# A change to a kernel

A Trainium2 kernel in raw Bass. Each change is traced through the code before it is run; then its result is given, and at the end why.

## The inputs

From the reference program:

~~~python
kernel_name = 'mk_gnn_resnorm_d4_gnn_r32_793c2e'
~~~

The reference program's inputs, by name, type and shape:

~~~text
x: float32 [3125, 256]
src: int32 [53125]
dst: int32 [53125]
edge_attr_32: float32 [53125, 32]
edge_type_3: int32 [53125]
edge_type_8: int32 [53125]
node_type_4: int32 [3125]
L0_gnn_k_linears: float32 [4, 256, 256]
L0_gnn_q_linears: float32 [4, 256, 256]
L0_gnn_v_linears: float32 [4, 256, 256]
L0_gnn_a_linears: float32 [4, 256, 256]
L0_gnn_relation_att: float32 [8, 4, 64, 64]
L0_gnn_relation_msg: float32 [8, 4, 64, 64]
L0_gnn_relation_pri: float32 [8, 4]
L0_gnn_skip: float32 [4]
L1_gnn_W_gc: float32 [256, 256]
L1_gnn_b_gc: float32 [256]
L1_gnn_W_res: float32 [256, 256]
L1_gnn_b_res: float32 [256]
L1_gnn_Wg: float32 [256, 64]
L1_gnn_bg: float32 [64]
L1_gnn_w1: float32 [64, 256, 512]
L1_gnn_b1: float32 [64, 512]
L1_gnn_w2: float32 [64, 512, 256]
L1_gnn_b2: float32 [64, 256]
L1_gnn_gamma: float32 [256]
L1_gnn_beta: float32 [256]
L2_gnn_W: float32 [256, 256]
L2_gnn_b: float32 [256]
L2_gnn_bn_w: float32 [256]
L2_gnn_bn_b: float32 [256]
L3_gnn_weights: float32 [3, 3, 256, 256]
L3_gnn_roots: float32 [3, 256, 256]
L3_gnn_biases: float32 [3, 256]
L3_gnn_edge_w: float32 [32, 256]
L3_gnn_edge_b: float32 [256]
~~~

## The kernel

This version passes the check below. Parts that the changes do not touch are left out, as marked.

~~~python
from contextlib import ExitStack
import concourse.bass as bass
from concourse import mybir
F32 = mybir.dt.float32
BF16 = mybir.dt.bfloat16
I32 = mybir.dt.int32
ALU = mybir.AluOpType
ACT = mybir.ActivationFunctionType
AX = mybir.AxisListType.X
N, E, D = 3125, 53125, 256
P = 125
NODE_TILES = N // P
EDGE_TILES = E // P
RING = 10
SLOTS = -(-(EDGE_TILES + NODE_TILES - 1) // RING) * RING
ROUNDS = SLOTS // RING
# ... lines 17 to 28 stand in the diff
SLOT_C, SLOT_P = 5, SLOTS // 5
BIG = 1e30
LN_EPS = 1e-5
def ds(i, n):
    return bass.ds(i, n)
class Chain:
    def __init__(self, eng, sem):
        self.eng, self.sem, self.base, self.n = eng, sem, 0, 0
    def at(self, base):
        self.base, self.n = base, 0
    def __call__(self, ins):
        self.n += 1
        ins.then_inc(self.sem, 1)
        self.eng.wait_ge(self.sem, self.base + self.n)
# ... lines 43 to 47 left out
    with eng.Fori(1, NODE_TILES // 2) as k:
        body(2 * k + 1, 1, k)
        body(2 * k + 2, 0, k + 1)
def by_slots(eng, body, slots=SLOTS):
    body(0, 0)
    with eng.Fori(1, slots // RING - 1) as i:
        body(i * RING, i)
    body(slots - RING, slots // RING - 1)
def before_end(s, r, ahead, slots=SLOTS):
    return not isinstance(s, int) or s + r + ahead < slots
def col(table, s, n=1):
    return table[:, s:s + n] if isinstance(s, int) else table[:, ds(s, n)]
# ... lines 60 to 71 stand in the diff
                do = Chain(v, dve)
                do(v.memset(c.ones[:, :], 1.0))
                v.wait_ge(made, 2)
                do(v.tensor_copy(c.iota[:, :], iota_i[:, :]))
                do(v.tensor_copy(c.part[:, :], part_i[:, :]))
                do(v.tensor_scalar(c.ident[:, :], c.iota[:, 0:128], c.part[:, :], None, ALU.is_equal))
                do(v.tensor_copy(c.ident16[:, :], c.ident[:, :]))
                do(v.tensor_scalar(c.below[:, :], c.iota[:, 0:128], c.part[:, :], None, ALU.is_gt))
def slot_tables(nc, c):
    with ExitStack() as ctx:
        def sb(name, shape, dt=F32):
            return ctx.enter_context(nc.sbuf_tensor(name, shape, dt))
# ... lines 84 to 98 left out
        load, pool_done, dve = c.sem("edge_loads"), c.sem("slot_iotas"), c.sem("slot_chain")
        blank, ask, mm_done, picked = (c.sem(n) for n in ("neighbours_blank", "table_asked", "table_mm", "picked"))
# ... lines 101 to 104 left out
        with nc.Block() as block:
# ... lines 106 to 123 left out
            def _(pool):
                pool.iota(slot_i[:, :], [[1, WSLOTS]], base=0, channel_multiplier=0).then_inc(pool_done, 1)
                pool.iota(row_i[:, :], [[JP, JC]], base=0, channel_multiplier=1).then_inc(pool_done, 1)
                pool.iota(border_i[:, :], [[1, WINS]], base=0, channel_multiplier=0).then_inc(pool_done, 1)
            @block.vector
            def _(v):
# ... lines 130 to 142 left out
                for turn, (width, tiles, slots, tables) in enumerate(kinds):
# ... lines 144 to 146 left out
                    v.sem_inc(ask, 1)
# ... lines 148 to 151 left out
                    v.sem_inc(ask, 1)
# ... lines 153 to 158 left out
                    v.sem_inc(ask, 1)
# ... lines 160 to 202 left out
                    v.sem_inc(ask, 1)
# ... lines 204 to 220 left out
def project(nc, c):
    with ExitStack() as ctx:
        def sb(name, shape, dt=F32):
            return ctx.enter_context(nc.sbuf_tensor(name, shape, dt))
# ... lines 225 to 231 left out
        load, cleared, dve, xm_ready, proj, proj_out, rel_mm, rel_act, rel_dve, rel_w = (
            c.sem(n) for n in ("proj_loads", "rel_cleared", "proj_chain", "masked_x", "projected", "proj_copied",
                               "related", "related_by_act", "related_by_dve", "rel_weights"))
        stored = [c.sem("kv_stored0"), c.sem("kv_stored1")]
        with nc.Block() as block:
            @block.sync
            def _(sp):
# ... lines 239 to 249 left out
                def body(t, b, uses):
                    sp.wait_ge(rel_act, 4 * t + 4)
                    sp.wait_ge(rel_dve, 4 * t + 4)
                    for k, table in enumerate((c.key_table, c.msg_table)):
                        to = table.rearrange("(r n) d -> n r d", r=RELS)
                        to = to[t * P:(t + 1) * P] if isinstance(t, int) else to[ds(t * P, P)]
                        sp.dma_start(to, stage[:, b, :, k * D:(k + 1) * D]).then_inc(stored[b], 16)
                by_tiles(sp, body)
                sp.wait_ge(stored[0], 32 * 13)
                sp.wait_ge(stored[1], 32 * 12)
            @block.vector
            def _(v):
# ... lines 262 to 270 left out
                v.sem_inc(rel_w, 1)
                def body(t, b, uses):
# ... lines 273 to 280 left out
                    for r in range(1, RELS, 2):
                        v.wait_ge(rel_mm, RELS * t + r + 1)
                        if r == 1 and known(t, 2):
                            v.wait_ge(stored[b], 32 * uses)
# ... lines 285 to 287 left out
            def _(a):
                def body(t, b, uses):
                    a.wait_ge(proj, t + 1)
                    tile = slice(t, t + 1) if isinstance(t, int) else ds(t, 1)
                    a.copy(c.nodes_b[:, tile, :], c.ps[0][0:P, 0:D].unsqueeze(1)).then_inc(proj_out, 1)
# ... lines 293 to 297 left out
                    for r in range(0, RELS, 2):
                        a.wait_ge(rel_mm, RELS * t + r + 1)
                        if r == 0 and known(t, 2):
                            a.wait_ge(stored[b], 32 * uses)
                        a.copy(stage[:, b, r, :], c.ps[3 + r % 4][0:P, :]).then_inc(rel_act, 1)
                by_tiles(a, body)
            @block.tensor
            def _(pe):
                def body(t, b, uses):
# ... lines 307 to 309 left out
                    steps = [(y, k) for y in range(NTYPES) for k in range(KC)]
# ... lines 311 to 333 left out
def gather_rows(pool, rows, ring, ring_used, copied, table, filled, let_go, slots=SLOTS):
    def body(s, i):
        for r in range(RING):
            if r % GROUP == 0:
                pool.wait_ge(copied, RING // GROUP * i + r // GROUP + 1)
                pool.sem_inc(let_go, 1)
            if known(s, 1):
                pool.wait_ge(ring_used, s + r - RING + 1)
                pool.sem_inc(let_go, 1)
            pool.indirect_dma_start(ring[:, r, :], None, table,
                                    bass.IndirectOffsetOnAxis(rows[:, r:r + 1], 0)).then_inc(filled[r], 16)
    by_slots(pool, body, slots)
def copy_rows(a, s, i, r, table, rows, filled, copied):
    if known(s, 1):
# ... lines 348 to 353 stand in the diff
            copy_rows(a, s, i, r, table, rows, filled, copied)
    by_slots(a, body, slots)
def one_hot(v, c, hot, s, r, hot_ready, key=None, columns=P, ahead=0):
    v.tensor_scalar(hot[:, (r + ahead) % RING, :], c.iota[0:P, 0:columns],
                    col(c.dloc if key is None else key, s + r + ahead), None, ALU.is_equal).then_inc(hot_ready, 1)
def attention_scores(nc, c):
    with ExitStack() as ctx:
        def sb(name, shape, dt=F32):
            return ctx.enter_context(nc.sbuf_tensor(name, shape, dt))
        keys = sb("keys", [P, RING, D])
        rows = sb("rows_a", [P, RING], I32)
        hot = sb("hot16", [P, RING, P], BF16)
        hot_t = sb("hot_t", [P, 2, P])
        prod = sb("prod", [P, BUFS, D])
        filled = [c.sem(f"keys_in{r}") for r in range(RING)]
        copied, let_go, hot_ready, turned, hot_t_ready, q_ready, prod_done, scored = (
            c.sem(n) for n in ("rows_copied_a", "pool_seen_a", "hot_ready_a", "turned_a", "hot_t_ready", "q_ready",
                               "prod_done", "scored"))
        with nc.Block() as block:
            @block.gpsimd
            def _(pool):
                gather_rows(pool, rows, keys, prod_done, copied, c.key_table, filled, let_go)
            @block.scalar
            def _(a):
                def body(s, i):
                    for r in range(RING):
                        if r % GROUP == 0:
                            copy_rows(a, s, i, r, c.kv_idx, rows, filled, copied)
                        a.wait_ge(turned, s + r + 1)
                        if known(s, 1) or r >= 2:
                            a.wait_ge(q_ready, s + r - 1)
                        a.copy(hot_t[:, r % 2, :], c.ps[r % 2][:, :].bitcast(BF16)[0:P, 0:P]).then_inc(hot_t_ready, 1)
                by_slots(a, body)
            @block.tensor
            def _(pe):
                def turn(s, r, ahead=0):
                    n = r + ahead
                    pe.wait_ge(hot_ready, s + n + 1)
# ... lines 392 to 395 left out
                def body(s, i):
                    for r in range(RING):
                        t = pe.value_load(col(c.tile_row, s + r), min_val=0, max_val=NODE_TILES - 1)
                        pe.wait_ge(hot_t_ready, s + r + 1)
                        if known(s, 1) or r >= BUFS:
                            pe.wait_ge(prod_done, s + r - BUFS + 1)
# ... lines 402 to 410 left out
            def _(v):
                def score(s, r):
                    v.wait_ge(prod_done, s + r + 1)
# ... lines 414 to 417 left out
                def body(s, i):
                    for r in range(RING):
                        v.wait_ge(q_ready, s + r + 1)
                        v.wait_ge(filled[r], 16 * (i + 1))
                        if known(s, 1) or r >= BUFS:
                            v.wait_ge(scored, s + r - BUFS + 1)
                        v.tensor_tensor(prod[:, r % BUFS, :], keys[:, r, :], c.ps[2 + r % BUFS][0:P, 0:D],
                                        ALU.mult).then_inc(prod_done, 1)
# ... lines 426 to 431 left out
def segment_softmax(nc, c):
    with ExitStack() as ctx:
        def sb(name, shape, dt=F32):
            return ctx.enter_context(nc.sbuf_tensor(name, shape, dt))
        CH = HEADS * SCAN_C
# ... lines 437 to 441 left out
        row = sb("row", [1, 2, CH])
        carry_row = sb("carry_row", [1, CH + 2])
        carry = sb("carry", [CH, 1])
        dve, pe_s, mm_done, out_t, dma_o, dma_i, ready = (
            c.sem(n) for n in ("softmax_chain", "softmax_turned", "softmax_mm", "seq_copied", "seq_stored",
                               "seq_loaded", "seq_ready"))
        n_turn = (HEADS + 2) * SLOT_C
        with nc.Block() as block:
            @block.vector
            def _(v):
# ... lines 452 to 456 left out
                v.sem_inc(ready, 1)
# ... lines 458 to 461 left out
                def scan(src, out, flags, step, at_last):
# ... lines 463 to 466 left out
                    v.sem_inc(ready, 1)
# ... lines 468 to 472 left out
                    mid = carry_row[0:1, 1:CH + 1]
                    do(v.tensor_tensor_scan(mid[:, ::step], row[0:1, 1, ::step], row[0:1, 0, ::step], -BIG,
                                            ALU.add, ALU.max))
                    v.sem_inc(ready, 1)
# ... lines 477 to 482 left out
                v.sem_inc(ready, 1)
                for n in range(HEADS * SLOT_C):
# ... lines 485 to 487 left out
                    v.tensor_tensor(at, at, c.ps[n % 8][0:P, 0:SLOT_P], ALU.subtract).then_inc(out_t, 1)
# ... lines 489 to 535 left out
            def _(a):
                a.wait_ge(out_t, n_turn + HEADS * SLOT_C)
                a.activation(c.edge_cols[:, :, 0:HEADS], c.score[:, :, :], ACT.Exp).then_inc(dma_o, 1)
# ... lines 539 to 543 left out
    to = to_of(t)
    v.tensor_tensor(to, to, part, ALU.add).then_inc(added, 1)
def weighted_messages(nc, c):
    W = D + EXTRA
    LAG = 2
    with ExitStack() as ctx:
        def sb(name, shape, dt=F32):
            return ctx.enter_context(nc.sbuf_tensor(name, shape, dt))
        got = sb("got_b", [P, RING, D])
        rows = sb("rows_b", [P, RING], I32)
        hot = sb("hot_b", [P, RING, P])
        msg = sb("msg_b", [P, BUFS, D])
        filled = [c.sem(f"msgs_in{r}") for r in range(RING)]
        copied, let_go, hot_ready, weighted, summed, added = (
            c.sem(n) for n in ("rows_copied_b", "pool_seen_b", "hot_ready_b", "weighted", "summed_b", "added_b"))
        clear = c.sem("acc_clear_b")
        with nc.Block() as block:
            @block.gpsimd
            def _(pool):
                gather_rows(pool, rows, got, weighted, copied, c.msg_table, filled, let_go)
            @block.scalar
            def _(a):
                copy_all_rows(a, c.kv_idx, rows, filled, copied)
# ... lines 567 to 607 left out
def attention_output(nc, c):
    with ExitStack() as ctx:
        def sb(name, shape, dt=F32):
            return ctx.enter_context(nc.sbuf_tensor(name, shape, dt))
# ... lines 612 to 618 left out
        load, dve, act_s, agg_ready, turned, masked, mixed, out_done = (
            c.sem(n) for n in ("att_loads", "att_chain", "att_act", "agg_ready", "agg_turned", "agg_masked",
                               "agg_mixed", "att_out"))
        with nc.Block() as block:
            @block.sync
            def _(sp):
                sp.dma_start(wa[:, :, :, :], c.wa.rearrange("t (c p) o -> p t c o", p=128)).then_inc(load, 16)
                sp.dma_start(skip[:, :], c.skip.partition_broadcast(P)).then_inc(load, 16)
                sp.dma_start(ntype_i[:, :], c.node_type_cols).then_inc(load, 16)
                sp.dma_start(c.nodes[:, :, :], c.x.rearrange("(t p) d -> p t d", p=P)).then_inc(load, 16)
            @block.scalar
            def _(a):
                a.wait_ge(load, 64)
                a.activation(gate_e[:, :], skip[:, :], ACT.Exp, scale=-1.0).then_inc(act_s, 1)
                a.wait_ge(dve, 2)
                a.activation(c.rdeg[:, :], c.cnt[:, :, 0], ACT.Sqrt).then_inc(act_s, 1)
# ... lines 635 to 674 left out
            def _(pe):
                pe.wait_ge(load, 64)
                def body(t, b, uses):
# ... lines 678 to 687 left out
                    steps = [(y, k) for y in range(NTYPES) for k in range(KC)]
# ... lines 689 to 693 left out
def row_norm(nc, c, name, src, to_dram, scale=None, final=False):
    with ExitStack() as ctx:
        def sb(n, shape, dt=F32):
            return ctx.enter_context(nc.sbuf_tensor(name + n, shape, dt))
        parts, mv = sb("_parts", [P, 2, 6]), sb("_mv", [P, 2, 2])
        mean, rstd = sb("_mean", [P, NODE_TILES]), sb("_rstd", [P, NODE_TILES])
        chain, seen, act_s, rows, stored = (c.sem(name + n) for n in ("_chain", "_seen", "_sqrt", "_rows", "_stored"))
        scaled = sb("_scaled", [P, NODE_TILES, D]) if scale is not None else c.nodes
# ... lines 702 to 728 left out
            def _(a):
                a.wait_ge(chain, 4 * NODE_TILES + 1)
                a.activation(rstd[:, :], rstd[:, :], ACT.Sqrt).then_inc(act_s, 1)
            @block.sync
            def _(sp):
                sp.wait_ge(rows, NODE_TILES * (1 if scale is None else 2))
                sp.dma_start(to_dram.rearrange("(t p) d -> p t d", p=P), scaled[:, :, :]).then_inc(stored, 16)
                sp.wait_ge(stored, 16)
EXPERTS, HIDDEN, TOPK, CAP = 64, 512, 2, 1024
# ... lines 738 to 740 left out
WRING = 4
# ... lines 742 to 748 left out
def out_degrees(nc, c):
    G = 5
    with ExitStack() as ctx:
        def sb(name, shape, dt=F32):
            return ctx.enter_context(nc.sbuf_tensor(name, shape, dt))
        src_i, lo, hi = sb("src_i", [P, EDGE_TILES], I32), sb("src_lo", [P, EDGE_TILES]), sb("src_hi", [P, EDGE_TILES])
        hot_lo, hot_hi = sb("hot_lo", [P, 2, G, P], BF16), sb("hot_hi", [P, 2, G, NODE_TILES], BF16)
        load, chain, hot_ready, counted, act_s = (
# ... lines 757 to 759 left out
            def _(sp):
                sp.dma_start(src_i[:, :], c.src.rearrange("(p k) -> p k", p=P)).then_inc(load, 16)
# ... lines 762 to 786 left out
            def _(a):
                a.wait_ge(chain, NODE_TILES + 3)
                a.activation(c.rout[:, :], c.rout[:, :], ACT.Sqrt).then_inc(act_s, 1)
            @block.tensor
            def _(pe):
                last = EDGE_TILES // G - 1
                def body(g, b, uses):
                    pe.wait_ge(hot_ready, 2 * g + 2)
                    for k in range(G):
                        mm = pe.matmul(c.ps[0][0:P, 0:NODE_TILES], hot_lo[:, b, k, :], hot_hi[:, b, k, :],
                                       start=(isinstance(g, int) and g == 0 and k == 0), stop=True,
                                       skip_group_check=True)
                    mm.then_inc(counted, 1)
                by_ring(pe, body, EDGE_TILES // G, 2)
def graph_sum(nc, c, name, table, acc):
    with ExitStack() as ctx:
        def sb(n, shape, dt=F32):
            return ctx.enter_context(nc.sbuf_tensor(name + n, shape, dt))
        got = sb("_got", [P, RING, D])
        rows = sb("_rows", [P, RING], I32)
        hot = sb("_hot", [P, RING, P])
        filled = [c.sem(f"{name}_in{r}") for r in range(RING)]
        copied, let_go, hot_ready, summed, added, clear = (
            c.sem(name + n) for n in ("_rows_copied", "_pool_seen", "_hot_ready", "_summed", "_added", "_clear"))
        with nc.Block() as block:
            @block.gpsimd
            def _(pool):
                gather_rows(pool, rows, got, summed, copied, table, filled, let_go)
            @block.scalar
            def _(a):
                copy_all_rows(a, c.src_idx, rows, filled, copied)
# ... lines 818 to 845 left out
def conv_and_router(nc, c, acc, x1, logits):
    with ExitStack() as ctx:
        def sb(name, shape, dt=F32):
            return ctx.enter_context(nc.sbuf_tensor(name, shape, dt))
# ... lines 850 to 856 left out
        load, chain, cat_ready, turned, t_ready, conv, x1_ready, x1_turned, x1_t_ready, routed, log_ready = (
            c.sem(n) for n in ("conv_loads", "conv_chain", "conv_cat_ready", "conv_turned", "conv_t_ready", "conv_done",
                               "x1_ready", "x1_turned", "x1_t_ready", "routed", "logits_ready"))
        copied = c.sem("conv_copied")
        with nc.Block() as block:
            @block.sync
            def _(sp):
                for k, a in enumerate((c.W_gc, c.W_res)):
                    sp.dma_start(w[:, k], a.rearrange("(c p) o -> p c o", p=128)).then_inc(load, 16)
                sp.dma_start(wg[:, :, :], c.Wg.rearrange("(c p) o -> p c o", p=128)).then_inc(load, 16)
                sp.dma_start(bias[:, :], c.b_gc.partition_broadcast(P)).then_inc(load, 16)
                sp.dma_start(bias2[:, :], c.b_res.partition_broadcast(P)).then_inc(load, 16)
                sp.dma_start(bg[:, :], c.bg.partition_broadcast(P)).then_inc(load, 16)
# ... lines 870 to 939 left out
def route(nc, c, x1, logits):
    with ExitStack() as ctx:
        def sb(name, shape, dt=F32):
            return ctx.enter_context(nc.sbuf_tensor(name, shape, dt))
        T, X = NODE_TILES, EXPERTS
# ... lines 945 to 947 left out
        both, before, work, run = sb("both", wide), sb("before", wide), sb("work", wide), sb("run", [P, T + 1, X])
        val = [sb("val0", [P, T]), sb("val1", [P, T])]
        idx, base, total = sb("idx", [P, T]), sb("base", [P, X]), sb("total", [P, X])
# ... lines 951 to 978 left out
            def _(a):
                a.wait_ge(run_ready, 1)
                a.activation(gap[:, :], gap[:, :], ACT.Exp).then_inc(act_s, 1)
                def body(t, b, uses):
                    a.wait_ge(pe_s, t + 1)
                    a.copy(flat(before[:, tile_at(t), :]), c.ps[b][0:P, 0:X]).then_inc(pfx, 1)
                by_tiles(a, body)
# ... lines 986 to 1058 left out
def experts(nc, c):
    with ExitStack() as ctx:
        def sb(name, shape, dt=F32):
            return ctx.enter_context(nc.sbuf_tensor(name, shape, dt))
# ... lines 1063 to 1069 left out
        loaded = [c.sem(f"weights_in{b}") for b in range(WRING)]
        turned, xt_ready, up, act_s, down, kept, mask_s, clear, stored, seen = (
            c.sem(n) for n in ("rows_turned", "rows_t_ready", "up_done", "gelu_done", "down_done", "rows_kept",
                               "row_mask_ready", "rows_clear", "expert_rows_stored", "expert_seen"))
        with nc.Block() as block:
            @block.sync
            def _(sp):
# ... lines 1077 to 1088 left out
                sp.dma_start(c.expert_table.rearrange("(j p) d -> p j d", p=P), y[:, :, :]).then_inc(stored, 16)
                sp.wait_ge(stored, 16)
            @block.tensor
            def _(pe):
# ... lines 1093 to 1100 left out
                def body(s, b, uses):
                    pe.wait_ge(loaded[b], 80 * (uses + 1))
# ... lines 1103 to 1121 left out
            def _(a):
                def body(s, b, uses):
                    a.wait_ge(up, s + 1)
                    if known(s, 2):
                        a.wait_ge(down, s - 1)
                    for m in range(HC):
                        a.activation(h[:, b % 2, m, :], c.ps[2 + b % 2][:, m * P:(m + 1) * P], ACT.Gelu,
                                     bias=b1[:, b, m:m + 1]).then_inc(act_s, 1)
                by_ring(a, body, STEPS, WRING)
            @block.vector
            def _(v):
                v.memset(y[:, :, :], 0.0).then_inc(clear, 1)
                v.wait_ge(clear, 1)
# ... lines 1135 to 1154 left out
def combine(nc, c, x1):
    with nc.sbuf_tensor("chosen0", [P, NODE_TILES, D], F32) as y0, nc.sbuf_tensor("chosen1", [P, NODE_TILES, D], F32) as y1:
        G = 5
        got = [c.sem(f"chosen_in{g}") for g in range(NODE_TILES // G)]
        added = c.sem("chosen_added")
        with nc.Block() as block:
            @block.gpsimd
            def _(pool):
                for t in range(NODE_TILES):
                    for k, y in enumerate((y0, y1)):
                        pool.indirect_dma_start(y[:, t, :], None, c.expert_table,
                                                bass.IndirectOffsetOnAxis(c.pos[k][:, t:t + 1], 0)).then_inc(got[t // G], 16)
            @block.vector
            def _(v):
                for t in range(NODE_TILES):
                    if t % G == 0:
                        v.wait_ge(got[t // G], 16 * G * TOPK)
                    for k, y in enumerate((y0, y1)):
                        if t or k:
                            v.wait_ge(added, 2 * t + k)
                        v.scalar_tensor_tensor(out=x1[:, t, :], in0=y[:, t, :], scalar=c.gate[k][:, t:t + 1],
                                               in1=x1[:, t, :], op0=ALU.mult, op1=ALU.add).then_inc(added, 1)
def batch_norm(nc, c, name, y, gamma, beta):
    with ExitStack() as ctx:
        def sb(n, shape, dt=F32):
            return ctx.enter_context(nc.sbuf_tensor(name + n, shape, dt))
        g, be = sb("_gamma", [P, D]), sb("_beta", [P, D])
        mean, rstd = sb("_mean", [P, D]), sb("_rstd", [P, D])
        sq = sb("_sq", [P, NODE_TILES, D])
        load, chain, mm, act_s = (c.sem(name + n) for n in ("_loads", "_chain", "_sums", "_act"))
# ... lines 1185 to 1189 left out
            def _(sp):
                sp.dma_start(g[:, :], gamma.partition_broadcast(P)).then_inc(load, 16)
                sp.dma_start(be[:, :], beta.partition_broadcast(P)).then_inc(load, 16)
            @block.tensor
            def _(pe):
                for k, src in enumerate((y, sq)):
                    if k:
                        pe.wait_ge(act_s, 1)
                    for t in range(NODE_TILES):
                        m = pe.matmul(c.ps[k][0:P, 0:D], c.ones[0:P, 0:P], src[:, t, :], start=(t == 0),
                                      stop=(t == NODE_TILES - 1))
                    m.then_inc(mm, 1)
            @block.scalar
            def _(a):
                a.wait_ge(chain, 2)
                a.activation(sq[:, :, :], y[:, :, :], ACT.Square).then_inc(act_s, 1)
                a.wait_ge(chain, 3)
                a.activation(rstd[:, :], rstd[:, :], ACT.Sqrt).then_inc(act_s, 1)
# ... lines 1208 to 1222 left out
def linear(nc, c, acc, y):
    with ExitStack() as ctx:
        def sb(name, shape, dt=F32):
            return ctx.enter_context(nc.sbuf_tensor(name, shape, dt))
        w, bias = sb("w_lin", [128, KC, D]), sb("lin_bias", [P, D])
        hs, ht = sb("lin_h", [P, 2, D]), sb("lin_ht", [128, 2, KC, P])
        load, ready, turned, t_ready, mixed, out = (
            c.sem(n) for n in ("lin_loads", "lin_h_ready", "lin_turned", "lin_t_ready", "lin_mixed", "lin_out"))
        with nc.Block() as block:
            @block.sync
            def _(sp):
                sp.dma_start(w[:, :, :], c.w_linT.rearrange("(c p) o -> p c o", p=128)).then_inc(load, 16)
                sp.dma_start(bias[:, :], c.b_lin.partition_broadcast(P)).then_inc(load, 16)
# ... lines 1236 to 1251 left out
            def _(a):
                def body(t, b, uses):
                    a.wait_ge(turned, t + 1)
                    if known(t, 2):
                        a.wait_ge(mixed, t - 1)
                    a.copy(ht[:, b], c.ps[b][:, 0:KC * P].rearrange("p (c n) -> p c n", n=P)).then_inc(t_ready, 1)
                by_tiles(a, body)
            @block.tensor
            def _(pe):
                pe.wait_ge(load, 32)
                def body(t, b, uses):
                    pe.wait_ge(ready, t + 1)
                    if known(t, 2):
                        pe.wait_ge(t_ready, t - 1)
                    for k in range(KC):
                        mm = pe.transpose(c.ps[b][:, k * P:(k + 1) * P], hs[:, b, k * 128:(k + 1) * 128], c.ident[0:P, 0:P])
                    mm.then_inc(turned, 1)
                    pe.wait_ge(t_ready, t + 1)
                    if known(t, 2):
                        pe.wait_ge(out, t - 1)
                    for k in range(KC):
# ... lines 1273 to 1294 stand in the diff
            def _(pool):
# ... lines 1296 to 1321 stand in the diff
                def scale(s, r, i, ahead=0):
                    n = r + ahead
# ... lines 1324 to 1330 stand in the diff
                        if before_end(s, r, EW - 1, WSLOTS):
                            scale(s, r, i, EW - 1)
                        pe.wait_ge(msg_ready, s + r + 1)
                        pe.wait_ge(hot_ready, s + r + 1)
                        if known(s, 1) or r >= 2:
                            pe.wait_ge(added, s + r - 1)
                        for k in range(KC):
# ... lines 1338 to 1351 stand in the diff
                    add_sum(v, c, s, n, c.win_row, WIN * (WINS - 1), summed, added, lambda t: acc[:, :, ds(t, WIN)],
                            c.ps[6 + n % 2][:, 0:KC * COLS].rearrange("p (g n) -> p g n", n=WIN))
                    if before_end(s, n, RING, WSLOTS):
                        one_hot(v, c, hot, s, n, hot_ready, c.win_key, COLS, RING)
                def body(s, i):
                    for r in range(RING):
                        v.wait_ge(scaled, s + r + 1)
                        v.wait_ge(filled[r], 16 * (i + 1))
                        if known(s, 1) or r >= BUFS:
                            v.wait_ge(msg_ready, s + r - BUFS + 1)
                        v.tensor_tensor(prod[:, r % BUFS, :], got[:, r, :], c.ps[r % EW][0:P, 0:D],
                                        ALU.mult).then_inc(prod_done, 1)
                        if known(s, 1) or r >= LAG:
# ... lines 1365 to 1370 left out
def relation_mix(nc, c, name, layer, acc, x_table):
    R = REL3 + 1
    with ExitStack() as ctx:
        def sb(n, shape, dt=F32):
            return ctx.enter_context(nc.sbuf_tensor(name + n, shape, dt))
# ... lines 1376 to 1378 left out
        load, agg_ready, turned, t_ready, mixed, chain, out, stored = (
            c.sem(name + n) for n in ("_loads", "_agg_ready", "_turned", "_t_ready", "_mixed", "_sum_chain", "_out",
                                      "_stored"))
        with nc.Block() as block:
            @block.sync
            def _(sp):
                sp.dma_start(w[:, 0:REL3], c.weights[layer].rearrange("r (c p) o -> p r c o", p=128)).then_inc(load, 16)
                sp.dma_start(w[:, REL3], c.roots[layer].rearrange("(c p) o -> p c o", p=128)).then_inc(load, 16)
                sp.dma_start(bias[:, :], c.biases[layer].partition_broadcast(P)).then_inc(load, 16)
                if x_table is not None:
                    sp.wait_ge(out, NODE_TILES)
                    sp.dma_start(x_table.rearrange("(t p) d -> p t d", p=P), c.nodes[:, :, :]).then_inc(stored, 16)
                    sp.wait_ge(stored, 16)
            @block.scalar
            def _(a):
                def body(t, b, uses):
                    at = slice(t * P, (t + 1) * P) if isinstance(t, int) else ds(t * P, P)
                    if known(t, 2):
                        a.wait_ge(mixed, t - 1)
                    a.copy(xs[:, b, :], flat(c.nodes[:, tile_at(t), :])).then_inc(agg_ready, 1)
                    a.copy(agg[:, b], acc[:, :, at]).then_inc(agg_ready, 1)
                by_tiles(a, body)
# ... lines 1401 to 1426 left out
            def _(v):
# ... lines 1428 to 1433 left out
                def last(t, b):
                    do.at(R * t)
                    v.wait_ge(mixed, t + 1)
                    part = bias[:, :]
                    for r in range(REL3):
# ... lines 1439 to 1441 left out
                        part = out_s[:, b, :]
# ... lines 1443 to 1449 left out
                    turn(t, b)
                    if known(t, 1):
                        last(t - 1, 1 - b)
                by_tiles(v, body)
                last(NODE_TILES - 1, (NODE_TILES - 1) % 2)
def program(nc, c):
    outer = ExitStack()
    with outer:
        c.in_use = []
        def sem(name):
            c.in_use.append(nc.alloc_semaphore(name))
            return c.in_use[-1]
# ... lines 1462 to 1468 stand in the diff
        c.ones = outer.enter_context(nc.sbuf_tensor("ones", [128, 128], F32))
        c.below = outer.enter_context(nc.sbuf_tensor("below", [128, 128], F32))
        c.tile_row = outer.enter_context(nc.sbuf_tensor("tile_row", [1, SLOTS], I32))
        c.edge_row = None
        c.win_row = outer.enter_context(nc.sbuf_tensor("win_row", [1, WSLOTS], I32))
        c.win_edge_row = outer.enter_context(nc.sbuf_tensor("win_edge_row", [1, WSLOTS], I32))
        c.win_key = outer.enter_context(nc.sbuf_tensor("win_key", [P, WSLOTS], F32))
        c.win_src = outer.enter_context(nc.sbuf_tensor("win_src", [P, WSLOTS], I32))
        c.dloc = outer.enter_context(nc.sbuf_tensor("dloc", [P, SLOTS], F32))
        c.src_idx = outer.enter_context(nc.sbuf_tensor("src_idx", [P, SLOTS], I32))
        c.cnt = outer.enter_context(nc.sbuf_tensor("cnt", [P, NODE_TILES, 1 + REL3], F32))
        c.rdeg = outer.enter_context(nc.sbuf_tensor("rdeg", [P, NODE_TILES], F32))
        c.nodes = outer.enter_context(nc.sbuf_tensor("nodes", [P, NODE_TILES, D], F32))
        c.nodes_b = outer.enter_context(nc.sbuf_tensor("nodes_b", [P, NODE_TILES, D], F32))
        c.key_table = nc.dram_tensor("key_table", (RELS * N, D), F32, kind="Internal").ap()
        c.msg_table = nc.dram_tensor("msg_table", (RELS * N, D), F32, kind="Internal").ap()
        c.seq_dram = nc.dram_tensor("seq_dram", (HEADS + 2, SLOTS, P), F32, kind="Internal").ap()
        c.max_dram = nc.dram_tensor("max_dram", (HEADS, SLOTS, P), F32, kind="Internal").ap()
# ... lines 1487 to 1492 stand in the diff
        with ExitStack() as layer0:
            c.kv_idx = layer0.enter_context(nc.sbuf_tensor("kv_idx", [P, SLOTS], I32))
            c.valid = layer0.enter_context(nc.sbuf_tensor("valid", [P, SLOTS], F32))
            c.starts = layer0.enter_context(nc.sbuf_tensor("starts", [P, SLOTS], F32))
            c.ends = layer0.enter_context(nc.sbuf_tensor("ends", [P, SLOTS], F32))
            c.edge_cols = layer0.enter_context(nc.sbuf_tensor("edge_cols", [P, SLOTS, EXTRA], F32))
            c.type_row = layer0.enter_context(nc.sbuf_tensor("type_row", [128, N], I32))
            slot_tables(nc, c)
            project(nc, c)
            c.score = layer0.enter_context(nc.sbuf_tensor("score", [P, SLOTS, HEADS], F32))
            attention_scores(nc, c)
            segment_softmax(nc, c)
# ... lines 1505 to 1509 left out
        with ExitStack() as layer1:
            x1 = c.nodes_b
            logits = layer1.enter_context(nc.sbuf_tensor("logits", [P, NODE_TILES, EXPERTS], F32))
            with nc.sbuf_tensor("acc1", [P, NODE_TILES, D], F32) as acc:
# ... lines 1514 to 1518 left out
            c.step_expert = layer1.enter_context(nc.sbuf_tensor("step_expert", [P, STEPS], F32))
            c.step_rows = layer1.enter_context(nc.sbuf_tensor("step_rows", [1, 2, STEPS], I32))
            route(nc, c, x1, logits)
            experts(nc, c)
            combine(nc, c, x1)
            batch_norm(nc, c, "bn1", x1, c.gamma, c.beta)
        row_norm(nc, c, "norm1", c.nodes_b, c.x_table[1])
        clear_semaphores(nc, c)
        with nc.sbuf_tensor("acc2", [P, NODE_TILES, D], F32) as acc:
            graph_sum(nc, c, "sum2", c.x_table[1], acc)
            linear(nc, c, acc, c.nodes_b)
        batch_norm(nc, c, "bn2", c.nodes_b, c.bn_w, c.bn_b)
# ... lines 1531 to 1536 stand in the diff
                relation_mix(nc, c, f"mix{layer}", layer, acc, c.x_table[3 + layer] if layer < 2 else None)
        add_input(nc, c)
        row_norm(nc, c, "norm3", c.nodes_b, c.out)
def clear_semaphores(nc, c):
    nc.all_engine_barrier()
    nc.clear_and_free_semaphores(c.in_use)
    c.in_use.clear()
    nc.all_engine_barrier()
def keep_input(nc, c):
    done = c.sem("input_kept")
    with nc.Block() as block:
        @block.vector
        def _(v):
            v.tensor_copy(c.nodes_b[:, :, :], c.nodes[:, :, :]).then_inc(done, 1)
def add_input(nc, c):
    done = c.sem("input_added")
    with nc.Block() as block:
        @block.vector
        def _(v):
            v.tensor_tensor(c.nodes_b[:, :, :], c.nodes_b[:, :, :], c.nodes[:, :, :], ALU.add).then_inc(done, 1)
# ... lines 1557 to 1591 left out
~~~

## The check

Each version is built for the chip and then run in the instruction-level simulator with its race detector on. The run must end, and the outputs must be finite and agree with the reference within bounds. A version can fail by a data race, a semaphore race, a deadlock, NaN or inf, wrong values, a read of memory that it has not written, or a refusal by the build. The simulator fills memory that was never written with NaN and refuses most reads of bytes that still belong to an earlier tile.

## Change 1, to the kernel above

~~~diff
--- before.py
+++ after.py
@@ -17,12 +17,14 @@
 GROUP = 2
 BUFS = RING // 2
 AHEAD = 2
-WIN, WINS = 50, -(-N // 50)
+WIN, WINS = 42, -(-N // 42)
+IOTA = max(128, 3 * WIN)
 WSLOTS = -(-(EDGE_TILES + WINS - 1) // RING) * RING
 JC, JP = 5, EDGE_TILES // 5
 KC = D // 128
 HEADS, DK = 4, 64
 NTYPES, RELS, REL3 = 4, 8, 3
+ATTRS = 32
 EXTRA = 8
 SCAN_C = 25
 SCAN_S = SLOTS // SCAN_C
@@ -60,12 +62,12 @@
 class Core:
     pass
 def constants(nc, c):
-    with nc.sbuf_tensor("iota_i", [128, REL3 * WIN], I32) as iota_i, nc.sbuf_tensor("part_i", [128, 1], I32) as part_i:
+    with nc.sbuf_tensor("iota_i", [128, IOTA], I32) as iota_i, nc.sbuf_tensor("part_i", [128, 1], I32) as part_i:
         made, dve = c.sem("iota_made"), c.sem("const_chain")
         with nc.Block() as block:
             @block.gpsimd
             def _(pool):
-                pool.iota(iota_i[:, :], [[1, REL3 * WIN]], base=0, channel_multiplier=0).then_inc(made, 1)
+                pool.iota(iota_i[:, :], [[1, IOTA]], base=0, channel_multiplier=0).then_inc(made, 1)
                 pool.iota(part_i[:, :], [[0, 1]], base=0, channel_multiplier=1).then_inc(made, 1)
             @block.vector
             def _(v):
@@ -348,6 +350,12 @@
         for k in range(GROUP):
             a.wait_ge(filled[r + k], 16 * i)
     a.copy(rows[:, r:r + GROUP], col(table, s + r, GROUP)).then_inc(copied, 1)
+def copy_first_rows(a, table, rows, filled, copied):
+    for r in range(0, RING, GROUP):
+        copy_rows(a, 0, 0, r, table, rows, filled, copied)
+def copy_next_rows(a, s, i, r, table, rows, filled, copied, slots=SLOTS):
+    if r % GROUP == GROUP - 1 and before_end(s, r, RING, slots):
+        copy_rows(a, s + RING, i + 1, r - GROUP + 1, table, rows, filled, copied)
 def copy_all_rows(a, table, rows, filled, copied, slots=SLOTS):
     def body(s, i):
         for r in range(0, RING, GROUP):
@@ -1273,22 +1281,106 @@
                         mm = pe.matmul(c.ps[2 + b][0:P, 0:D], ht[:, b, k, :], w[:, k, :], start=(k == 0), stop=(k == KC - 1))
                     mm.then_inc(mixed, 1)
                 by_tiles(pe, body)
+PARTS = 3
+def split_edge_product(nc, c):
+    G, H = 5, 2
+    T, K = EDGE_TILES // G, ATTRS // H
+    steps = [(g, h) for g in range(G) for h in range(H)]
+    with ExitStack() as ctx:
+        def sb(name, shape, dt=F32):
+            return ctx.enter_context(nc.sbuf_tensor(name, shape, dt))
+        a = sb("attr_in", [T, 2, K, P])
+        parts = sb("attr_split", [T, 2, PARTS, K, 2, P], BF16)
+        w, w_parts = sb("edge_w_in", [ATTRS + 1, D]), sb("edge_w_split", [ATTRS + 1, PARTS, D], BF16)
+        loaded = [c.sem(f"attr_loaded{b}") for b in range(2)]
+        stored = [c.sem(f"attr_stored{b}") for b in range(2)]
+        w_load, w_chain, w_done, w_put, high, rest, mid, low, high_copy, high_copy2, mid_copy = (
+            c.sem(n) for n in ("edge_w_loads", "edge_w_chain", "edge_w_done", "edge_w_put", "attr_high", "attr_rest",
+                               "attr_mid", "attr_low", "attr_high_copy", "attr_high_copy2", "attr_mid_copy"))
+        with nc.Block() as block:
+            @block.sync
+            def _(sp):
+                def fetch(n):
+                    g, h = steps[n]
+                    sp.dma_start(a[:, n % 2], c.attrT[g * T:(g + 1) * T, h * K:(h + 1) * K, :])\
+                        .then_inc(loaded[n % 2], 16)
+                sp.dma_start(w[0:ATTRS, :], c.edge_w).then_inc(w_load, 16)
+                sp.dma_start(w[ATTRS:ATTRS + 1, :], c.edge_b).then_inc(w_load, 16)
+                fetch(0)
+                fetch(1)
+                for n, (g, h) in enumerate(steps):
+                    sp.wait_ge(low, n + 1)
+                    if n + 2 < len(steps):
+                        fetch(n + 2)
+                    for copy in (high_copy, high_copy2, mid_copy):
+                        sp.wait_ge(copy, n + 1)
+                    sp.dma_start(c.attr_parts[g * T:(g + 1) * T].rearrange("j (q k) b e -> j q (k b e)", q=PARTS)
+                                 [:, :, h * K * 2 * P:(h + 1) * K * 2 * P],
+                                 parts[:, n % 2].rearrange("j q k b e -> j q (k b e)")).then_inc(stored[n % 2], 16)
+                sp.wait_ge(w_done, 1)
+                for row, b, part in ((0, 0, 0), (1, 0, 1), (2, 0, 2), (0, 1, 0), (1, 1, 1), (2, 1, 0)):
+                    sp.dma_start(c.ew_parts[row * ATTRS:(row + 1) * ATTRS, b, :], w_parts[0:ATTRS, part, :])\
+                        .then_inc(w_put, 16)
+                for q in range(PARTS):
+                    row = PARTS * ATTRS + q
+                    sp.dma_start(c.ew_parts[row:row + 1, 0, :], w_parts[ATTRS:ATTRS + 1, q, :]).then_inc(w_put, 16)
+                sp.wait_ge(w_put, 16 * (2 * PARTS + PARTS))
+                for b in range(2):
+                    sp.wait_ge(stored[b], 16 * (len(steps) // 2))
+            @block.scalar
+            def _(act):
+                for n in range(len(steps) + 1):
+                    if n < len(steps):
+                        act.wait_ge(loaded[n % 2], 16 * (n // 2 + 1))
+                        if n >= 2:
+                            act.wait_ge(stored[n % 2], 16 * (n // 2))
+                        act.copy(parts[:, n % 2, 0, :, 0, :], a[:, n % 2]).then_inc(high, 1)
+                        act.wait_ge(high, n + 1)
+                        act.copy(parts[:, n % 2, 1, :, 0, :], parts[:, n % 2, 0, :, 0, :]).then_inc(high_copy, 1)
+                    if n >= 1:
+                        act.wait_ge(rest, n)
+                        act.copy(parts[:, (n - 1) % 2, 0, :, 1, :], a[:, (n - 1) % 2]).then_inc(mid, 1)
+            @block.gpsimd
+            def _(pool):
+                for n in range(len(steps)):
+                    pool.wait_ge(high, n + 1)
+                    pool.tensor_copy(parts[:, n % 2, 2, :, 0, :], parts[:, n % 2, 0, :, 0, :]).then_inc(high_copy2, 1)
+            @block.vector
+            def _(v):
+                do = Chain(v, w_chain)
+                v.wait_ge(w_load, 32)
+                do(v.tensor_copy(w_parts[:, 0, :], w[:, :]))
+                do(v.tensor_tensor(w[:, :], w[:, :], w_parts[:, 0, :], ALU.subtract))
+                do(v.tensor_copy(w_parts[:, 1, :], w[:, :]))
+                do(v.tensor_tensor(w_parts[:, 2, :], w[:, :], w_parts[:, 1, :], ALU.subtract))
+                v.sem_inc(w_done, 1)
+                for n in range(len(steps) + 1):
+                    if n < len(steps):
+                        v.wait_ge(high, n + 1)
+                        v.tensor_tensor(a[:, n % 2], a[:, n % 2], parts[:, n % 2, 0, :, 0, :], ALU.subtract)\
+                            .then_inc(rest, 1)
+                    if n >= 1:
+                        b = (n - 1) % 2
+                        v.wait_ge(mid, n)
+                        v.tensor_tensor(parts[:, b, 2, :, 1, :], a[:, b], parts[:, b, 0, :, 1, :], ALU.subtract)\
+                            .then_inc(low, 1)
+                        v.tensor_copy(parts[:, b, 1, :, 1, :], parts[:, b, 0, :, 1, :]).then_inc(mid_copy, 1)
 def relation_pass(nc, c, name, table, acc):
-    ATTRS, COLS, LAG, EW = 32, REL3 * WIN, 2, BUFS
+    COLS, LAG, EW = REL3 * WIN, 2, BUFS
+    K = PARTS * ATTRS
     with ExitStack() as ctx:
         def sb(n, shape, dt=F32):
             return ctx.enter_context(nc.sbuf_tensor(name + n, shape, dt))
         got = sb("_got", [P, RING, D])
         rows = sb("_rows", [P, RING], I32)
         hot = sb("_hot", [P, RING, COLS])
-        attr = sb("_attr", [ATTRS + 1, RING, P])
-        ew = sb("_ew", [ATTRS + 1, D])
+        attr = sb("_attr", [K + PARTS, RING, 2, P], BF16)
         prod = sb("_prod", [P, BUFS, D])
         msg = sb("_msg", [P, BUFS, D])
         filled = [c.sem(f"{name}_in{r}") for r in range(RING)]
         attr_in = [c.sem(f"{name}_attr_in{r}") for r in range(RING)]
-        (load, copied, let_go, hot_ready, scaled, prod_done, msg_ready, summed, added, clear) = (
-            c.sem(name + n) for n in ("_loads", "_rows_copied", "_pool_seen", "_hot_ready", "_edge_scale", "_prod_done",
+        (copied, let_go, hot_ready, scaled, prod_done, msg_ready, summed, added, clear) = (
+            c.sem(name + n) for n in ("_rows_copied", "_pool_seen", "_hot_ready", "_edge_scale", "_prod_done",
                                       "_msg_ready", "_summed", "_added", "_clear"))
         with nc.Block() as block:
             @block.gpsimd
@@ -1296,26 +1388,24 @@
                 gather_rows(pool, rows, got, prod_done, copied, table, filled, let_go, WSLOTS)
             @block.sync
             def _(sp):
-                sp.dma_start(ew[0:ATTRS, :], c.edge_w).then_inc(load, 16)
-                sp.dma_start(ew[ATTRS:ATTRS + 1, :], c.edge_b).then_inc(load, 16)
                 def body(s, i):
                     for r in range(RING):
                         j = sp.value_load(col(c.win_edge_row, s + r), min_val=0, max_val=EDGE_TILES - 1)
                         if known(s, 1):
                             sp.wait_ge(scaled, s + r - RING + 1)
-                        sp.dma_start(attr[0:ATTRS, r, :], c.attrT[ds(j, 1)].rearrange("a k e -> (a k) e"))\
+                        sp.dma_start(attr[0:K, r], c.attr_parts[ds(j, 1)].rearrange("a k b e -> (a k) b e"))\
                             .then_inc(attr_in[r], 16)
                 by_slots(sp, body, WSLOTS)
             @block.scalar
             def _(a):
                 def body(s, i):
                     for r in range(RING):
-                        if r % GROUP == 0:
-                            copy_rows(a, s, i, r, c.win_src, rows, filled, copied)
                         a.wait_ge(prod_done, s + r + 1)
                         if known(s, 1) or r >= BUFS:
                             a.wait_ge(summed, s + r - BUFS + 1)
                         a.activation(msg[:, r % BUFS, :], prod[:, r % BUFS, :], ACT.Relu).then_inc(msg_ready, 1)
+                        copy_next_rows(a, s, i, r, c.win_src, rows, filled, copied, WSLOTS)
+                copy_first_rows(a, c.win_src, rows, filled, copied)
                 by_slots(a, body, WSLOTS)
             @block.tensor
             def _(pe):
@@ -1324,7 +1414,9 @@
                     pe.wait_ge(attr_in[n % RING], 16 * (i + n // RING + 1))
                     if known(s, 1) or n >= EW:
                         pe.wait_ge(prod_done, s + n - EW + 1)
-                    pe.matmul(c.ps[n % EW][0:P, 0:D], attr[:, n % RING, :], ew[:, :], start=True,
+                    pe.matmul(c.ps[n % EW][0:P, 0:D], attr[:, n % RING, 0, :], c.ew_parts[:, 0, :], start=True,
+                              stop=False)
+                    pe.matmul(c.ps[n % EW][0:P, 0:D], attr[0:K, n % RING, 1, :], c.ew_parts[0:K, 1, :], start=False,
                               stop=True).then_inc(scaled, 1)
                 def body(s, i):
                     for r in range(RING):
@@ -1338,14 +1430,13 @@
                             mm = pe.matmul(c.ps[6 + r % 2][:, k * COLS:(k + 1) * COLS],
                                            msg[:, r % BUFS, k * 128:(k + 1) * 128], hot[:, r, :], start=True, stop=True)
                         mm.then_inc(summed, 1)
-                pe.wait_ge(load, 32)
                 pe.wait_ge(clear, 2)
                 for r in range(EW - 1):
                     scale(0, r, 0)
                 by_slots(pe, body, WSLOTS)
             @block.vector
             def _(v):
-                v.memset(attr[ATTRS:ATTRS + 1, :, :], 1.0).then_inc(clear, 1)
+                v.memset(attr[K:K + PARTS, :, 0, :], 1.0).then_inc(clear, 1)
                 v.memset(acc[:, :, :], 0.0).then_inc(clear, 1)
                 v.wait_ge(clear, 2)
                 def add(s, n):
@@ -1462,7 +1553,7 @@
         c.sem = sem
         c.pair = [outer.enter_context(nc.psum_tensor(f"banks{k}", [128, 1024], F32)) for k in range(4)]
         c.ps = [c.pair[k // 2][:, k % 2 * 512:(k % 2 + 1) * 512] for k in range(8)]
-        c.iota = outer.enter_context(nc.sbuf_tensor("iota", [128, REL3 * WIN], F32))
+        c.iota = outer.enter_context(nc.sbuf_tensor("iota", [128, IOTA], F32))
         c.part = outer.enter_context(nc.sbuf_tensor("part", [128, 1], F32))
         c.ident = outer.enter_context(nc.sbuf_tensor("ident", [128, 128], F32))
         c.ident16 = outer.enter_context(nc.sbuf_tensor("ident16", [128, 128], BF16))
@@ -1487,6 +1578,7 @@
         c.x_table = [nc.dram_tensor(f"x_table{k}", (N, D), F32, kind="Internal").ap() for k in range(5)]
         c.row_table = nc.dram_tensor("row_table", (N * TOPK, D), F32, kind="Internal").ap()
         c.expert_table = nc.dram_tensor("expert_table", (N * TOPK, D), F32, kind="Internal").ap()
+        c.attr_parts = nc.dram_tensor("attr_parts", (EDGE_TILES, PARTS * ATTRS, 2, P), BF16, kind="Internal").ap()
         c.rout = outer.enter_context(nc.sbuf_tensor("rout", [P, NODE_TILES], F32))
         constants(nc, c)
         out_degrees(nc, c)
@@ -1531,6 +1623,8 @@
         row_norm(nc, c, "norm2", c.nodes_b, c.x_table[2])
         clear_semaphores(nc, c)
         keep_input(nc, c)
+        c.ew_parts = outer.enter_context(nc.sbuf_tensor("ew_parts", [PARTS * (ATTRS + 1), 2, D], BF16))
+        split_edge_product(nc, c)
         for layer in range(3):
             with nc.sbuf_tensor(f"acc3_{layer}", [128, KC * REL3, WIN * WINS], F32) as acc:
                 relation_pass(nc, c, f"rel{layer}", c.x_table[2 + layer], acc)
~~~

### Trace

1. The hunks, in order.
 - Constants: `WIN` 50→42, `WINS` 63→75, `WSLOTS` 490→500, new `IOTA` = 128, module-level `ATTRS`.
 - `constants`: `iota_i` is 128 wide instead of 150.
 - New helpers `copy_first_rows` and `copy_next_rows` touch `rows`, `copied`, `filled`.
 - New `split_edge_product`: `a`, `parts`, `w`, `w_parts`, DRAM `attr_parts`, SBUF `ew_parts`, 15 semaphores.
 - `relation_pass`: `attr` becomes bf16 [99,10,2,125], `ew` and `load` disappear, the scale matmul becomes two, row copies move, and the memset moves to partitions 96 to 98.
 - `program`: `iota` width, `attr_parts`, `ew_parts`, and the call.

2. Sizes from `WIN`. `-(-3125 // 42)` is 75. 425+74 = 499 rounds to `WSLOTS` 500, so there are 50 rounds. `acc` has 42·75 = 3150 columns, the same as 50·63. The largest window start is `WIN * (WINS - 1)` = 3108, and 3108+42 = 3150 stays inside. `relation_mix` reads up to column 3125. COLS = 126, and `KC * COLS` = 252 floats fit one 512-float bank. The code that builds `win_row` and `win_key` is left out; a 500-float row would still fit a bank.

3. Iota. Does a printed reader need more than 128 columns? `c.iota[:, 0:128]` uses exactly 128, `one_hot` uses 125 or 126. All are covered by `IOTA`.

4. Row copies. `copy_first_rows` makes five copies for round 0 with no wait, giving `copied` = 5. The pool needs `RING // GROUP * i + r // GROUP + 1`, which is 1 to 5 in round 0. In `body(0, 0)` at r=1, `before_end(0, 1, 10, 500)` holds, so `copy_rows(a, 10, 1, 0, ...)` waits `filled[0]` and `filled[1]` ≥ 16, then copies columns 10 and 11. `copied` becomes 6, the value wanted at i=1, r=0.
 In the middle, i=20 at r=9 copies for round 21 group 8, with count 5+5·20+5 = 110; the pool at i=21, r=8 wants 105+4+1 = 110. Last: the Fori ends at i=48, which fills round 49. In `body(490, 49)`, 490+r+10 < 500 is false. The total is 250, and the pool's last wait is 5·49+5 = 250.

5. May a row copy overwrite indices a gather still reads? The wait `filled[r + k]` ≥ 16·i is the full count of the preceding gather on that slot, and the next gather cannot start before `copied`. No two gathers on one slot overlap.

6. Could the moved copy close a cycle? ACT reaches it after `prod_done` of slot s+r, and Vector issued that product after `filled[r]` ≥ 16·(i+1), so the wait is already met. The pool's next round needs only `copied` and `prod_done`. Vector's adds lag by two and need `summed`, which needs `msg_ready` of earlier slots. There is no cycle.

7. Shapes in the split. T = 85, K = 16, ten steps. `attr_parts[g*T:...]` rearranged is [85, 3, 8000], and the slice of 4000 at h·4000 matches `parts[:, n % 2]` as [85, 3, 4000]. The five g and two h cover 425 tiles and 32 attributes. In bytes, `a` is 16000 and `parts` 48000 per partition, without an `acc` live; together that is below the 75600 of `acc`.

8. Reads and writes of `a`. The chain is load → `high` → `rest` → `mid` → `low`. `fetch(n + 2)` follows `sp.wait_ge(low, n + 1)`. The low subtraction was issued after `mid` ≥ n+1, mid after `rest` ≥ n+1, rest after `high` ≥ n+1. Every reader and the in-place writer is finished. The in-place result of Vector is read again by Vector for `low`; `v.wait_ge(mid, n)` carries completion of `rest` through ACT.

9. Reads and writes of `parts`. The store waits `low`, `high_copy`, `high_copy2` and `mid_copy`, all n+1; q0/b0 is covered by `high` behind `high_copy`. Reuse at n=2: `act.wait_ge(stored[0], 16)`, and at n=9 `stored[1]` ≥ 64, four stores. The pool and Vector writes of that slot follow `high` or `mid` of the same step, hence that wait. The b=0 and b=1 writers running together touch disjoint 125-element runs.

10. Progress. ACT n=0 gives high 1; n=1 gives high 2, then waits `rest` 1 and gives mid 1. Vector gives rest 1, rest 2, then low 1. SP fetches step 2 and stores step 0. ACT n=2 then has `loaded[0]` 32 and `stored[0]` 16, and gives mid 2 after rest 2. Final: ACT at n=10 waits rest 10, Vector waits mid 10, SP ends at 80 on each `stored`.
 Shared counts: the Trainium skill's DMA page warns that two DMAs in flight on one semaphore make intermediate counts ambiguous. `w_load` is waited at its full 32, `w_put` at 144 for nine DMAs, and each `stored` or `loaded` slot has one in flight at a time.

11. Values. b=0 rows hold high, high, high against w0, w1, w2; b=1 rows hold mid, mid, low against w0, w1, w0, from `(0, 1, 0), (1, 1, 1), (2, 1, 0)`. Bias rows 96, 97, 98 carry the three parts against ones. Only products near 2^-24 are dropped. The split of `w` runs under `Chain`, with a completion wait after every instruction, and `w_done` follows.

12. Is any matmul operand unwritten? `attr[:, ., 0, :]` reads 99 partitions: 0–95 by DMA under `attr_in`, 96–98 by the memset under `clear` 2. The second matmul takes only `attr[0:K, ., 1, :]` and `ew_parts[0:K, 1, :]`, so unwritten rows 96–98 of b=1 are never read. `ew_parts` was completed by the `w_put` wait, which replaces the removed `load` wait. The memset starts at partition 96, a quadrant start.

13. PSUM group. The first matmul has `start=True`, the second `start=False` on the same [125, 256] of the same bank, with no matmul between. The PSUM page says such a write adds where the bit is set. `scaled` sits on the second, and matmuls complete in program order, so it releases `attr` for both. Banks 0–4 and 6–7 remain apart.

14. Resources. After `clear_semaphores` the visible count is 1+15+3·29+3·8+1+5 = 133, below the 256 on the core, of which some are reserved. In `relation_pass`, `hot` shrinks by 960 bytes, `attr` stays at 5000 and `ew_parts` takes the 1024 of `ew`; growth is negligible.

15. Weighing. No printed line gives a fault. The riskiest access is the reuse of `parts` and `a` across four engines, closed by `act.wait_ge(stored[n % 2], 16 * (n // 2))` and `sp.wait_ge(low, n + 1)`. The remaining risk is in the unprinted window tables with width 42. The forecast is a pass.

Verdict before the run: it passes the check (chance of passing: 88 in 100).

### Result

The version passed the check.

## Why change 1 passed

A near version failed with a semaphore race:

~~~text
SemaphoreRace: SP (I-10121) waits for semaphore $113 attr_copies >= 3, which can be met by Pool (I-10242) (incremented it to 2) and also by DVE (I-10279) (incremented it to 5): on hardware the wait may pass after either.
~~~

From that version to this one:

~~~diff
--- before.py
+++ after.py
@@ -1295,7 +1295,7 @@
         loaded = [c.sem(f"attr_loaded{b}") for b in range(2)]
         stored = [c.sem(f"attr_stored{b}") for b in range(2)]
-        w_load, w_chain, w_done, w_put, high, rest, mid, low, copies = (
+        w_load, w_chain, w_done, w_put, high, rest, mid, low, high_copy, high_copy2, mid_copy = (
             c.sem(n) for n in ("edge_w_loads", "edge_w_chain", "edge_w_done", "edge_w_put", "attr_high", "attr_rest",
-                               "attr_mid", "attr_low", "attr_copies"))
+                               "attr_mid", "attr_low", "attr_high_copy", "attr_high_copy2", "attr_mid_copy"))
         with nc.Block() as block:
             @block.sync
@@ -1313,5 +1313,6 @@
                     if n + 2 < len(steps):
                         fetch(n + 2)
-                    sp.wait_ge(copies, 3 * (n + 1))
+                    for copy in (high_copy, high_copy2, mid_copy):
+                        sp.wait_ge(copy, n + 1)
                     sp.dma_start(c.attr_parts[g * T:(g + 1) * T].rearrange("j (q k) b e -> j q (k b e)", q=PARTS)
                                  [:, :, h * K * 2 * P:(h + 1) * K * 2 * P],
@@ -1336,5 +1337,5 @@
                         act.copy(parts[:, n % 2, 0, :, 0, :], a[:, n % 2]).then_inc(high, 1)
                         act.wait_ge(high, n + 1)
-                        act.copy(parts[:, n % 2, 1, :, 0, :], parts[:, n % 2, 0, :, 0, :]).then_inc(copies, 1)
+                        act.copy(parts[:, n % 2, 1, :, 0, :], parts[:, n % 2, 0, :, 0, :]).then_inc(high_copy, 1)
                     if n >= 1:
                         act.wait_ge(rest, n)
@@ -1344,5 +1345,5 @@
                 for n in range(len(steps)):
                     pool.wait_ge(high, n + 1)
-                    pool.tensor_copy(parts[:, n % 2, 2, :, 0, :], parts[:, n % 2, 0, :, 0, :]).then_inc(copies, 1)
+                    pool.tensor_copy(parts[:, n % 2, 2, :, 0, :], parts[:, n % 2, 0, :, 0, :]).then_inc(high_copy2, 1)
             @block.vector
             def _(v):
@@ -1364,5 +1365,5 @@
                         v.tensor_tensor(parts[:, b, 2, :, 1, :], a[:, b], parts[:, b, 0, :, 1, :], ALU.subtract)\
                             .then_inc(low, 1)
-                        v.tensor_copy(parts[:, b, 1, :, 1, :], parts[:, b, 0, :, 1, :]).then_inc(copies, 1)
+                        v.tensor_copy(parts[:, b, 1, :, 1, :], parts[:, b, 0, :, 1, :]).then_inc(mid_copy, 1)
 def relation_pass(nc, c, name, table, acc):
     COLS, LAG, EW = REL3 * WIN, 2, BUFS
~~~

The place most easily broken is the store of `parts[:, n % 2]`, which reads copies made by three engines. The kept lines are `for copy in (high_copy, high_copy2, mid_copy):` and `sp.wait_ge(copy, n + 1)`. ACT alone raises `high_copy`, Pool alone `high_copy2` and Vector alone `mid_copy`, once per step, so n+1 on each means that engine's copy of step n has finished. The q0 blocks and the low block are covered by `high` and `low`.

The near version used one counter and `sp.wait_ge(copies, 3 * (n + 1))`. For step 0, ACT and Pool can already add four (steps 0 and 1 each), because ACT issues its step 1 copy before `mid` 1. The count of 3 can therefore arrive without Vector's `mid_copy` of step 0. The message shows it: Pool raised `attr_copies` to 2, DVE to 5, and the wait is for 3. `sp.wait_ge(low, n + 1)` does not help, since Vector issues that copy after the `low` instruction. On a chip the store could then send an unfinished mid copy to `attr_parts` (not run).

The rule, taken from the message: a wait must not be satisfiable by another engine's increment that is ordered neither after the wait nor after the increments the wait counts.

The trace in hindsight. The forecast was right. Step 9 decided it: it lists `low`, `high_copy`, `high_copy2` and `mid_copy`, all at n+1, before the store. It does not say why three counters are used, and step 10 tests shared counts for DMA only; that each counter has a single incrementing engine is left unsaid. Recounted: 133 semaphores, 250 row copies, `stored` 80, `w_put` 144, 64000 bytes for `a` and `parts` all stand. Step 2 rested on left-out builders of `win_row` and `win_key`. The pass settles in the simulator the doubt of step 15 about those tables at width 42.

To carry over. When a new pipeline stage waits for work from several engines that can run a step ahead, check that each awaited counter is raised by the compute instructions of one engine only, or that every increment the wait does not count is ordered after the wait or after the increments it counts. A summed target such as `3 * (n + 1)` can be met by the next step's increments.
